# A change to a kernel

A Trainium2 kernel in raw Bass. Each change is traced through the code before it is run; then its result is given, and at the end why.

## The inputs

From the reference program:

~~~python
kernel_name = 'mk_metaformer_d2_conv_nchw256_r4_a02302'
~~~

The reference program's inputs, by name, type and shape:

~~~text
x: float32 [16, 64, 16, 16]
L0_conv_ca_w1: float32 [4, 64]
L0_conv_ca_b1: float32 [4]
L0_conv_ca_w2: float32 [64, 4]
L0_conv_ca_b2: float32 [64]
L0_conv_sa_w: float32 [1, 64, 3, 3]
L0_conv_sa_b: float32 [1]
L0_conv_tp_w1: float32 [4, 64]
L0_conv_tp_b1: float32 [4]
L0_conv_tp_w2: float32 [1, 4]
L0_conv_tp_b2: float32 [1]
L0_ffn_router_w: float32 [8, 64]
L0_ffn_w1: float32 [8, 64, 64]
L0_ffn_b1: float32 [8, 64]
L0_ffn_w2: float32 [8, 64, 64]
L0_ffn_b2: float32 [8, 64]
L1_conv_Wq: float32 [128, 64]
L1_conv_bq: float32 [128]
L1_conv_Wk: float32 [16, 64]
L1_conv_bk: float32 [16]
L1_conv_Wv: float32 [16, 64]
L1_conv_bv: float32 [16]
L1_conv_Wo: float32 [64, 128]
L1_conv_bo: float32 [64]
L1_ffn_Wr: float32 [64, 8]
L1_ffn_br: float32 [8]
L1_ffn_W1: float32 [8, 64, 64]
L1_ffn_b1: float32 [8, 64]
L1_ffn_g1: float32 [8, 64]
L1_ffn_be1: float32 [8, 64]
L1_ffn_m1: float32 [8, 64]
L1_ffn_v1: float32 [8, 64]
L1_ffn_W2: float32 [8, 64, 64]
L1_ffn_b2: float32 [8, 64]
L1_ffn_g2: float32 [8, 64]
L1_ffn_be2: float32 [8, 64]
L1_ffn_m2: float32 [8, 64]
L1_ffn_v2: float32 [8, 64]
L1_ffn_Wo: float32 [8, 64, 64]
L1_ffn_bo: float32 [8, 64]
~~~

## The kernel

This version passes the check below. Parts that the changes do not touch are left out, as marked.

~~~python
from contextlib import ExitStack
import numpy as np
import concourse.bass as bass
from concourse import mybir
F32 = mybir.dt.float32
F32R = mybir.dt.float32r
F16 = mybir.dt.float16
BF16 = mybir.dt.bfloat16
ALU = mybir.AluOpType
ACT = mybir.ActivationFunctionType
AX_X = mybir.AxisListType.X
P = 128
C = 64
B, H, W = 16, 16, 16
N = H * W
HALVES = 2
BH = B // HALVES
COLS = BH * N
Q = 512
NQ = COLS // Q
CR = 4
PARTS = 3
TAPS = 9
E = 8
PAIRS = E // 2
HEADS, KD = 8, 16
PITCH = W + 1
MAP = PITCH * (H + 1)
LEAD = PITCH + 1
FLAT = 2 * MAP
# ... lines 31 to 34 left out
POS = np.float32(QUANT) * np.float32(C * N - 1)
# ... lines 36 to 38 left out
RANK = C * N - LOW
assert C * N < 4 ** 2 * RANK
# ... lines 41 to 46 stand in the diff
LEVELS = (SPAN * SCALE / 9, SPAN * SCALE / 81)
APART = SCALE / 32
# ... lines 49 to 51 left out
GROUP = 8
# ... lines 53 to 56 left out
DVE_COLS = COLS - ACT_COLS
def weight_columns():
    return [
        ("center", P), ("mean", P), ("eps", 4), ("tap_th", 40), ("tp_b1", 1), ("tp_w2", P), ("tp_b2", 1),
# ... lines 61 to 65 left out
        ("head_mask", P),
# ... lines 67 to 69 left out
AT = {}
NCOL = 0
for _name, _n in weight_columns():
    AT[_name] = (NCOL, NCOL + _n)
    NCOL += _n
EARLY = AT["router"][0]
FIRST = AT["tap_th"][0]
def metaformer_kernel(nc, x_dram, weights_dram, out_dram):
    ctx = ExitStack()
    with ctx:
        def sb(name, shape, dt=F32):
            return ctx.enter_context(nc.sbuf_tensor(name, shape, dt))
        def sem(name):
            return ctx.enter_context(nc.semaphore(name))
        WT = sb("weights", [P, NCOL])
        def w(name, rows=slice(0, P), cols=None):
            a, b = AT[name]
            if cols is not None:
                a, b = a + cols.start, a + cols.stop
            return WT[rows, a:b]
        X = sb("x_resid", [P, COLS])
        HID = sb("hidden_of_all_tokens", [P, BH * COLS])
        QX, QT, SW, REL, AB, SQ, XC, RS = (HID[:, i * COLS:(i + 1) * COLS] for i in range(BH))
# ... lines 93 to 99 stand in the diff
        CW = sb("channel_weights", [P, BH])
        thr = sb("threshold", [P, 1])
# ... lines 102 to 110 left out
        ladder2 = sb("second_ladder", [P, BH, 8])
        sampled = sb("sample_counts", [P, 64], BF16)
        sampled2 = sb("second_sample_counts", [P, 72], BF16)
# ... lines 114 to 120 stand in the diff
        fine = sb("fine_level", [P, 1])
        base = sb("interval_base", [P, 3])
        at = sb("count_at", [P, 4])
# ... lines 124 to 130 left out
        spread = sb("kept_spread", [P, GROUP * KEPT + 2])
        less = XC[:, 0:KEPT * GROUP * KEPT].rearrange("p (i j) -> p i j", i=KEPT)
        LESS = [XC[:, at:at + BH * 4 * n].bitcast(BF16).rearrange("p (b l t) -> p b l t", b=BH, l=8) for at, n in zip((0, 512), SAMPLES)]
# ... lines 134 to 137 left out
        spread2 = sb("picked_spread", [P, 2, GROUP])
# ... lines 139 to 153 left out
        TILES = B * N // P
# ... lines 155 to 174 left out
        head_mask4 = sb("head_mask_of_4", [P, C])
# ... lines 176 to 214 left out
        PS = ctx.enter_context(nc.psum_tensor("ps", [P, 8, Q], F32))
        w_in, w2_in, late_in = sem("weights_in"), sem("weights2_in"), sem("late_weights_in")
        x_in = [sem(f"x_in{q}") for q in range(NQ)]
        xc_ready, xc_copied, sq_ready, var_ready = sem("xc_ready"), sem("xc_copied"), sem("sq_ready"), sem("var_ready")
        ln_taken, rs_ready, t_ready = sem("ln_taken"), sem("rs_ready"), sem("t_ready")
        abs_ready, q_in, rounded_ready = sem("abs_ready"), sem("quantile_in"), sem("rounded_ready")
        half_ready, bit_ready = sem("half_ready"), sem("bit_ready")
        step_ready, group_ready = sem("step_ready"), sem("group_ready")
        ladder_set, less_set, sample_set, sample_sum, under_set, ones_set = (sem(n) for n in (
            "ladder_set", "less_set", "sample_set", "sample_sum", "under_set", "ones_set"))
        tp_in, split_set = sem("tp_in"), sem("split_set")
        base_set, at_set, full_dve, full_act, full_sum, miss_set, slope_set = (sem(n) for n in (
            "base_set", "at_set", "full_dve", "full_act", "full_sum", "miss_set", "slope_set"))
        zeroed, taps_ready, taps_out, th_out, shifted_in = sem("zeroed"), sem("taps_ready"), sem("taps_out"), sem("th_out"), sem("shifted_in")
        rel_ready, rel_out, sw_ready, sw_out = sem("rel_ready"), sem("rel_out"), sem("sw_ready"), sem("sw_out")
        ca_ready, ca1_out, cw_ready = (sem(n) for n in ("ca_ready", "ca1_out", "cw_ready"))
        u_ready, comp_ready = sem("u_ready"), sem("complement_ready")
# ... lines 232 to 241 left out
        y_taken, top_used = sem("y_taken"), sem("top_used")
        kb_in, bq_in, bq_zeroed, bq_split, bq_stacked = (sem(n) for n in ("kb_in", "bq_in", "bq_zeroed", "bq_split", "bq_stacked"))
        mask4_ready = sem("mask4_ready")
# ... lines 245 to 258 left out
        low_ready, below_ready, pick_chain, pick_ready, pick_spread, branch_ready = (sem(n) for n in ("low_ready", "below_ready", "pick_chain", "pick_ready", "pick_spread", "branch_ready"))
        warm_ready = sem("warm_ready")
        x4_ready = sem("x4_ready")
        diff_ready, mask_ready, gated_ready, x1_ready = sem("diff_ready"), sem("mask_ready"), sem("gated_ready"), sem("x1_ready")
        out_done = sem("out_done")
        def cols(q, n=Q):
            return slice(q * n, (q + 1) * n)
        def maps(ap):
# ... lines 267 to 272 stand in the diff
            def __call__(self, ins):
                self.n += 1
# ... lines 275 to 278 left out
        def center_bank(n, q):
            return ((0, 1, 5, 6), (4, 5, 6, 7), (0, 1, 4, 5), (2, 2, 0, 1))[n][q]
# ... lines 281 to 284 left out
        def ln_pe_center(pe, n, q, x_wait):
            x_wait(q)
            pe.matmul(PS[:, center_bank(n, q)], w("center"), X[:, cols(q)], start=True, stop=True).then_inc(xc_ready, 1)
        def ln_pe_var(pe, n, q):
            pe.wait_ge(sq_ready, 4 * n + q + 1)
            if 4 * n + q >= 2:
                pe.wait_ge(ln_taken, 4 * n + q - (n < 3))
            pe.matmul(PS[:, var_bank(n, q)], w("mean"), SQ[:, cols(q)], start=True, stop=True).then_inc(var_ready, 1)
        def ln_pool_square(pool, n, q):
            pool.wait_ge(xc_copied, 4 * n + q + 1)
            pool.tensor_tensor(SQ[:, cols(q)], XC[:, cols(q)], XC[:, cols(q)], ALU.mult).then_inc(sq_ready, 1)
        def ln_act_rstd(act, n, q, eps_col):
            act.wait_ge(var_ready, 4 * n + q + 1)
            if n:
                act.wait_ge(t_ready, 4 * n)
            act.activation(RS[:, cols(q)], PS[:, var_bank(n, q)], ACT.Ln, bias=w("eps", cols=slice(eps_col, eps_col + 1))).then_inc(ln_taken, 1)
            act.wait_ge(ln_taken, 4 * n + q + 1)
            act.activation(RS[:, cols(q)], RS[:, cols(q)], ACT.Exp, scale=-0.5).then_inc(rs_ready, 1)
        def ln_dve_copy(dve, n, q):
            dve.wait_ge(xc_ready, 4 * n + q + 1)
            if n:
                dve.wait_ge(t_ready, 4 * n)
            dve.tensor_copy(XC[:, cols(q)], PS[:, center_bank(n, q)]).then_inc(xc_copied, 1)
        def ln_dve_scale(dve, n, q, t_free=None):
            dve.wait_ge(rs_ready, 4 * n + q + 1)
            dve.wait_ge(xc_copied, 4 * n + q + 1)
            if t_free:
                t_free(q)
            dve.tensor_tensor(T[:, cols(q)], XC[:, cols(q)], RS[:, cols(q)], ALU.mult).then_inc(t_ready, 1)
# ... lines 314 to 324 left out
        LO, HI = slice(0, C), slice(C, P)
        def keep_clock(pe, ap, bank, n):
# ... lines 327 to 333 stand in the diff
        Z_BANK = (4, 5, 6, 7)
        CB_BANK = (0, 1, 2)
# ... lines 336 to 338 left out
        TURNED = 8
# ... lines 340 to 345 left out
        def _(sp):
            x_v = x_dram.rearrange("(h b) c y x -> h c b (y x)", h=HALVES)
            sp.dma_start(WT[:, 0:FIRST], weights_dram[:, 0:FIRST]).then_inc(w_in, 16)
# ... lines 349 to 355 stand in the diff
            sp.wait_ge(rows_zeroed, 1)
            a = AT["bq"][0]
            with nc.allow_non_contiguous_dma(reason="a column of biases turned into rows"):
                for h in range(HALVES):
                    for k in range(PARTS):
                        sp.dma_start(bq_rows[C * h + k:C * h + k + 1, :], weights_dram[:, a:a + 1].rearrange("p o -> o p")).then_inc(bq_in, 16)
            sp.wait_ge(ones_set, 1)
# ... lines 363 to 373 stand in the diff
                    at = C * h + E * k
# ... lines 375 to 387 stand in the diff
                    sp.dma_start(kb4[32 * j:32 * j + 32, :], weights_dram[0:32, a:a + 1]).then_inc(kb_in, 16)
                sp.dma_start(vb[:, :], weights_dram[32:64, a:a + 1]).then_inc(kb_in, 16)
            sp.wait_ge(bq_split, 4)
            for h in range(HALVES):
                for k in range(PARTS):
                    at_row = slice(C * h + k, C * h + k + 1)
                    sp.dma_start(BQ[at_row, :], bq_parts[at_row, k]).then_inc(bq_stacked, 16)
            o_v = out_dram.rearrange("(h b) c y x -> h c b (y x)", h=HALVES)
            for u in range(NQ):
                sp.wait_ge(x4_ready, 2 * u + 2)
                for h in range(HALVES):
                    sp.dma_start(o_v[h, :, 2 * u:2 * u + 2], X[h * C:(h + 1) * C, cols(u)].rearrange("c (b n) -> c b n", n=N)).then_inc(out_done, 16)
            sp.wait_ge(out_done, 16 * HALVES * NQ)
        @block.tensor
        def _(pe):
            pe.wait_ge(warm_ready, 1)
            keep_clock(pe, XC, 7, 3)
# ... lines 405 to 424 stand in the diff
                pe.matmul(PS[:, 2, at:at + (64, 72)[n]], lhs[:, :], rhs[:, :], start=True, stop=True).then_inc(sample_sum, 1)
            def hidden_of_tokens():
                pe.wait_ge(t_ready, NQ)
                for t in range(2 * BH):
                    last = pe.matmul(PS[:, 3, cols(t // 2, 8)], T[:, cols(t, P)], w("ca_w1"), start=t % 2 == 0, stop=t % 2 == 1)
# ... lines 430 to 434 left out
                last.then_inc(ca_ready, 1)
            def channel_weights(_):
# ... lines 437 to 452 stand in the diff
                pe.wait_ge(dve_counted, r + 1)
                pe.wait_ge(act_counted, r + 1)
                pe.matmul(PS[:, 0, 0:2], group16[:, :], counts[:, :], start=True, stop=True).then_inc(counted, 1)
            def sum_full(n):
                pe.wait_ge(full_dve, n + 1)
                pe.wait_ge(full_act, n + 1)
                if n:
# ... lines 460 to 466 stand in the diff
            sample_count(0)
            hidden_of_tokens()
# ... lines 469 to 476 left out
            center_input(1)
# ... lines 478 to 485 stand in the diff
            pe.matmul(PS[:, 1, 0:GROUP * KEPT + 2], w("group"), spread[:, :], start=True, stop=True).then_inc(pick_spread, 1)
            center_input(3)
            pe.wait_ge(pick_ready, 2)
            pe.matmul(PS[:, 2, 0:2 * GROUP], w("group"), spread2[:, :, :].rearrange("p s j -> p (s j)"), start=True, stop=True).then_inc(pick_spread, 1)
            pe.wait_ge(pick_ready, 3)
# ... lines 491 to 507 left out
            def route(q):
                pe.wait_ge(t_ready, NQ + q + 1)
                if q == 2:
                    pe.wait_ge(ln_taken, 2 * NQ)
                for j in range(4 * q, 4 * q + 4):
                    for h, rows in enumerate((LO, HI)):
# ... lines 514 to 527 stand in the diff
                    pe.wait_ge(t_ready, NQ + u + 1)
                if s >= 2:
                    pe.wait_ge(gelu_done, 2 * (s - 1))
                for h, rows in enumerate((LO, HI)):
                    z = tile_of(2 * s + h, Z_BANK)
                    for e, out in ((2 * p, LO), (2 * p + 1, HI)):
                        last = pe.matmul(z[out], pair("w1", e, C, rows), T[rows, cols(u)], start=True, stop=True)
# ... lines 535 to 537 left out
            def moe_share(s):
# ... lines 539 to 543 left out
                for h, rows in enumerate((LO, HI)):
# ... lines 545 to 548 left out
                    for e, out in enumerate((LO, HI)):
                        last = pe.matmul(cb[out], SEL[rows, cols(2 * p + e, C)], CT[rows, cols(u)], start=True, stop=True)
                    last.then_inc(cb_ready, 1)
            def moe_turn(g):
# ... lines 553 to 558 left out
                bank = (CB_BANK[0], CB_BANK[2 * TURNED % 3])[g]
                for j in range(8):
                    last = pe.transpose(PS[:, bank].bitcast(BF16)[:, cols(j, P)], combine3[:, 16 * g + 2 * j:16 * g + 2 * j + 2].rearrange("p t s -> p (t s)"), ident16[:, :])
                last.then_inc(ct_ready, 1)
            def moe_bias(u):
                if u:
                    pe.wait_ge(y_taken, (0, 1, 1, 2)[u])
                if u == 2:
                    pe.wait_ge(gelu_done, 2 * STEPS - 3)
                for k in range(PARTS):
                    for h, out in enumerate((LO, HI)):
                        pe.matmul(PS[out, Y_BANK[u]], B2[:, k, cols(h, C)], CT[:, cols(u)], start=k == 0, stop=False)
            def moe_down(s):
# ... lines 572 to 575 left out
                for h, out in enumerate((LO, HI)):
# ... lines 577 to 579 left out
            pe.wait_ge(xc_copied, 2 * NQ)
            moe_up(0)
            route(1)
            moe_up(1)
            route(2)
            moe_up(2)
            route(3)
# ... lines 587 to 599 left out
                if s == TURNED - 2:
                    moe_turn(1)
# ... lines 602 to 612 stand in the diff
                if u >= 2:
                    pe.wait_ge(q_copied, 4 * u - 6)
                for h, rows in enumerate((LO, HI)):
                    pe.matmul(PS[:, query_bank(2 * u + h)].rearrange("p (k c) -> p k c", c=P), ones16[rows, :], BQ[rows, :].unsqueeze(1).to_broadcast([C, 4, P]),
                              start=True, stop=False, skip_group_check=True)
                for k in range(4):
                    for h, rows in enumerate((LO, HI)):
                        last = pe.matmul(PS[:, query_bank(2 * u + h), cols(k, P)], T[rows, cols(4 * u + k, P)], w("wq", rows, cols(h, P)),
                                         start=False, stop=True, skip_group_check=True)
# ... lines 622 to 628 left out
            def attend(u):
# ... lines 630 to 632 left out
                for b in range(2):
                    for h in range(HALVES):
                        last = pe.matmul(PS[cols(h, C), 6 + u % 2, cols(b, N)], MB[:, h, 2 * u + b], QS[:, (2 * u + h) % 4, cols(b, N)], start=True, stop=True)
                last.then_inc(a_ready, 1)
            pe.wait_ge(bq_stacked, 16 * HALVES * PARTS)
            for q in range(NQ):
                pe.wait_ge(t_ready, 2 * NQ + q + 1)
                if q == 0:
                    pe.wait_ge(xc_copied, 2 * NQ + 2)
# ... lines 642 to 736 left out
            def f_mid(s):
# ... lines 738 to 747 left out
                pe.matmul(zc[LO], w2[HI], hc[HI], start=True, stop=True).then_inc(z2_ready, 1)
            def f_down(s):
# ... lines 750 to 754 left out
                first, final = p == 0, p == PAIRS - 1
# ... lines 756 to 759 left out
                pe.matmul(y2[LO], pair("f_wo", p, C, HI), HW[HI, c], start=first, stop=final).then_inc(wo_done, 1)
# ... lines 761 to 776 left out
            def f_bias_spread():
                pe.wait_ge(ft_out, 1)
                pe.matmul(PS[:, Z2_BANK[2], 0:N], f_bias[:, :], fT[:, :], start=True, stop=True).then_inc(fb_ready, 1)
            pe.wait_ge(ln_taken, 4 * NQ)
            pe.wait_ge(xc_copied, 4 * NQ)
# ... lines 782 to 807 left out
        def _(act):
            x_v = x_dram.rearrange("(h b) c y x -> h c b (y x)", h=HALVES)
            for q in range(NQ):
                act.dma_start(X[C:P, cols(q)].rearrange("c (b n) -> c b n", n=N), x_v[1, :, 2 * q:2 * q + 2]).then_inc(x_in[q], 16)
            act.preload_act_table_set("natural_log_exp_and_others")
            act.wait_ge(w_in, 16)
            for q in range(NQ + 1):
                if q < NQ:
                    ln_act_rstd(act, 0, q, 0)
# ... lines 817 to 829 stand in the diff
            def channel_hidden(_):
                act.wait_ge(ca_ready, 2)
                act.activation(ca_h[:, :], PS[0:8, 3, 64:64 + BH], ACT.Relu, bias=w("ca_b1", slice(0, 8)), scale=1.0 / N).then_inc(ca1_out, 1)
            def channel_weights(_):
                act.wait_ge(ca_ready, 3)
                act.activation(CW[:, :], PS[:, 3, 72:72 + BH], ACT.Sigmoid, bias=w("ca_b2")).then_inc(cw_ready, 1)
            def spatial_weights(q):
                act.wait_ge(sw_ready, q + 1)
                act.activation(SW[:, cols(q)], PS[:, SW_BANK[q % 3]], ACT.Sigmoid, bias=w("sa_b")).then_inc(sw_out, 1)
            act.wait_ge(var_ready, NQ)
            def count_below_act(r0):
                r = r0 if isinstance(r0, int) else act.snap(r0)
                act.wait_ge(thr_ready, r + 1)
                with nc.allow_low_precision(reason="whole numbers up to 2048"):
                    act.activation(SQ[:, 0:ACT_COLS], QT[:, DVE_COLS:COLS], ACT.Sigmoid, bias=thr[:, 0:1], scale=-1.0,
                                   accum_out=counts[:, 1:2]).then_inc(act_counted, 1)
            def full_below(n):
# ... lines 847 to 849 left out
                first = DVE_COLS if n else 0
                with nc.allow_low_precision(reason="whole numbers up to 2048"):
                    act.activation(SQ[:, 0:COLS - first], QT[:, first:COLS], ACT.Sigmoid, bias=at[:, n + 1:n + 2], scale=-1.0,
# ... lines 853 to 856 left out
            act.activation(pooled[:, :], PS[:, 3, 0:BH * 8], ACT.Copy).then_inc(ca1_out, 1)
# ... lines 858 to 866 left out
            act.activation(SQ[:, :], QT[:, :], ACT.Sigmoid, bias=low[:, 0:1], scale=-1.0,
                           accum_out=spread[:, GROUP * KEPT:GROUP * KEPT + 1]).then_inc(below_ready, 1)
# ... lines 869 to 879 left out
            for q in range(NQ):
                act.wait_ge(diff_ready, 2 * q + 2)
                act.activation(AB[:, cols(q)], AB[:, cols(q)], ACT.Sigmoid, scale=10.0 / SCALE).then_inc(mask_ready, 1)
            act.preload_act_table_set("natural_log_exp_and_others")
            act.wait_ge(below_ready, 1)
            act.wait_ge(late_in, 16)
            act.activation(bn_a[:, :], w("bn_v"), ACT.Ln, bias=w("eps", cols=slice(2, 3))).then_inc(bn_rs, 1)
# ... lines 887 to 890 left out
            def moe_gelu(s):
                p = s % PAIRS
                act.wait_ge(z_ready, s + 1)
                for t in (2 * s, 2 * s + 1):
                    act.activation(HID[:, cols(t)], tile_of(t, Z_BANK), ACT.Gelu, bias=w("b1", cols=slice(p, p + 1))).then_inc(gelu_done, 1)
# ... lines 896 to 949 left out
            act.activation(CTX[:, :], PS[0:32, 2, 0:N], ACT.Identity, bias=vb[:, 0:1]).then_inc(cx_out, 1)
# ... lines 951 to 973 left out
            def f_h1(s):
# ... lines 975 to 980 left out
                for t in (2 * s, 2 * s + 1):
                    act.activation(h1_tile(t), tile_of(t, Z1_BANK), ACT.Relu, bias=bn_c[:, p:p + 1], scale=bn_a[:, p:p + 1]).then_inc(h1_ready, 1)
# ... lines 983 to 988 left out
            for g in (1, 3):
                act.wait_ge(fb_ready, (2, 5)[g // 2])
                act.activation(FW[:, 2 * g:2 * g + 2], PS[:, Y2_BANK[1]].rearrange("p (g n) -> p g n", g=2), ACT.Copy).then_inc(fw_act, 1)
                if g == 1:
                    act.wait_ge(fb_ready, 3)
                    act.activation(FB[:, :], PS[:, Z2_BANK[2], 0:N], ACT.Copy).then_inc(fb_out, 1)
# ... lines 995 to 998 left out
        def _(dve):
            dve.memset(XC[:, 0:Q], 0.0).then_inc(warm_ready, 1)
            dve.memset(step[:, :], SEARCH).then_inc(chain_v, 1)
            dve.memset(thr[:, :], SEARCH / 2 - STEP / 2).then_inc(thr_ready, 1)
            dve.memset(TP[:, :], 0.0).then_inc(ones_set, 1)
# ... lines 1004 to 1006 left out
            for h, rows in enumerate((LO, HI)):
                dve.memset(half_b[rows, cols(h, C)], 1.0).then_inc(ones_set, 1)
                dve.memset(to_layout[rows, :].rearrange("p (b h j) -> p b h j", h=HALVES, j=GROUP)[:, :, h], 1.0).then_inc(ones_set, 1)
# ... lines 1010 to 1016 left out
            dve.wait_ge(t_ready, NQ)
            dve.wait_ge(sq_ready, NQ)
            dve.wait_ge(ladder_set, 2)
            def by_level(ap, n, t):
                return ap.unsqueeze(2).to_broadcast([P, n, 8, t])
            def by_sample(ap, n, t):
                return ap.unsqueeze(3).to_broadcast([P, n, 8, t])
            AB_B = AB.rearrange("p (b n) -> p b n", b=BH)
# ... lines 1025 to 1031 stand in the diff
                dve.tensor_reduce(sampled[:, :], LESS[0].rearrange("p b l t -> p (b l) t"), AX_X, ALU.add).then_inc(sample_set, 1)
            dve.wait_ge(sample_sum, 1)
            dve.tensor_scalar(under[:, :, :], PS[:, 2, 256:320].rearrange("p (b l) -> p b l", b=BH), QUANT * C * SAMPLES[0], None, ALU.is_lt).then_inc(under_set, 1)
            dve.wait_ge(under_set, 1)
            dve.tensor_reduce(coarse[:, :], under[:, :, :], AX_X, ALU.add).then_inc(under_set, 1)
            dve.wait_ge(under_set, 2)
            dve.scalar_tensor_tensor(ladder2[:, :, :], coarse[:, :].unsqueeze(2).to_broadcast([P, BH, 8]), LEVELS[0],
# ... lines 1039 to 1045 stand in the diff
                dve.tensor_reduce(sampled2[:, 0:64], LESS[1].rearrange("p b l t -> p (b l) t"), AX_X, ALU.add).then_inc(sample_set, 1)
            dve.wait_ge(q_in, 16 * BH)
            dve.tensor_scalar(QT[:, :], QT[:, :], TOP, TOP, ALU.add, ALU.subtract).then_inc(rounded_ready, 1)
            dve.wait_ge(w2_in, 16)
            dve.wait_ge(sample_sum, 2)
            dve.scalar_tensor_tensor(under2[:, 0:64].rearrange("p (b l) -> p b l", b=BH), PS[:, 2, 320:384].rearrange("p (b l) -> p b l", b=BH), QUANT * C * SAMPLES[1],
                                     w("gt_sel").unsqueeze(2).to_broadcast([P, BH, 8]), ALU.is_lt, ALU.mult).then_inc(under_set, 1)
# ... lines 1053 to 1056 left out
            for k in range(2):
                dve.tensor_scalar(at[:, k:k + 1], fine[:, :], LEVELS[1], LEVELS[1] / 2 + (2 * k - 1) * APART, ALU.mult, ALU.add).then_inc(at_set, 1)
            def full_below(n):
# ... lines 1060 to 1063 left out
                with nc.allow_low_precision(reason="whole numbers up to 2048"):
                    dve.tensor_scalar(XC[:, 0:last], QT[:, 0:last], at[:, t:t + 1], None, ALU.is_lt, ALU.add,
# ... lines 1066 to 1079 left out
            dve.tensor_scalar(at[:, 2:3], miss[:, 0:1], slope[:, 2:3], at[:, 0:1], ALU.mult, ALU.add).then_inc(at_set, 1)
# ... lines 1081 to 1086 left out
            dve.tensor_scalar(at[:, 3:4], miss[:, 1:2], slope[:, 2:3], at[:, 2:3], ALU.mult, ALU.add).then_inc(at_set, 1)
# ... lines 1088 to 1107 left out
            def set_bit(n):
                dve.wait_ge(counted, n)
                dve.tensor_scalar(bit[:, :], PS[:, 0, 0:1], PS[:, 0, 1:2], C * N - RANK + 0.5, ALU.add, ALU.is_lt).then_inc(bit_ready, 1)
# ... lines 1111 to 1131 left out
            dve.tensor_tensor(spread[:, 0:GROUP * KEPT].rearrange("p (g k) -> p g k", k=KEPT), w("mask8").unsqueeze(2).to_broadcast([P, GROUP, KEPT]),
                              kept[:, :].unsqueeze(1).to_broadcast([P, GROUP, KEPT]), ALU.mult).then_inc(pick_ready, 1)
# ... lines 1134 to 1146 left out
            dve.tensor_tensor(spread2[:, :, :], w("mask8").unsqueeze(1).to_broadcast([P, 2, GROUP]),
                              picked1[:, :].unsqueeze(2).to_broadcast([P, 2, GROUP]), ALU.mult).then_inc(pick_ready, 1)
# ... lines 1149 to 1154 left out
            dve.scalar_tensor_tensor(fail[:, :], both[:, 1:2], TOP, fail0[:, :], ALU.is_ge, ALU.add).then_inc(pick_ready, 1)
# ... lines 1156 to 1162 left out
            with dve.If(dve.value_load(fail_int[0:1, 0:1], min_val=0, max_val=P * P) > 0):
# ... lines 1164 to 1166 left out
                dve.tensor_scalar(XC[:, :], QT[:, :], thr[:, 0:1], None, ALU.is_gt).then_inc(chain_v, 1)
                dve.wait_ge(chain_v, 2)
                dve.tensor_scalar(QX[:, :], QT[:, :], -1.0, TOP, ALU.mult, ALU.add).then_inc(comp_ready, 1)
# ... lines 1170 to 1179 left out
                dve.tensor_scalar(flag[:, :], PS[:, 0, 1:2], C * N - RANK + 1.5, None, ALU.is_lt).then_inc(chain_v, 1)
# ... lines 1181 to 1189 left out
            dve.wait_ge(gt_spread, 1)
            dve.tensor_scalar(neg_gt[:, :], PS[:, 2, 0:BH], -1.0, None, ALU.mult).then_inc(top_used, 1)
# ... lines 1192 to 1198 stand in the diff
                        c = cols(b, N)
# ... lines 1200 to 1205 stand in the diff
            T16 = TILES // 2
            def by_token(ap, g, n=E):
# ... lines 1208 to 1258 left out
            def shares_out(g):
                dve.wait_ge(ct_ready, g + 1)
                bank = (CB_BANK[0], CB_BANK[2 * TURNED % 3])[g]
                dve.tensor_copy(CT[:, cols(g, 1024)], PS[:, bank].bitcast(BF16)).then_inc(ct_out, 1)
# ... lines 1263 to 1404 left out
            def f_scale(s):
# ... lines 1406 to 1409 left out
                for t, e in ((2 * s, 2 * p), (2 * s + 1, 2 * p + 1)):
                    dve.scalar_tensor_tensor(HW[:, t % PAIRS].rearrange("p (b n) -> p b n", n=N), tile_of(t, Z2_BANK).rearrange("p (b n) -> p b n", n=N),
                                             neg_c2[:, e:e + 1], FW[:, e].unsqueeze(1).to_broadcast([P, 2, N]), ALU.max, ALU.mult).then_inc(hw_ready, 1)
# ... lines 1413 to 1427 left out
            dve.tensor_copy(fT3[:, :], PS[0:PARTS * E, 5].bitcast(BF16)[:, 0:N]).then_inc(t3_out, 1)
            dve.wait_ge(ft_ready, 1)
            dve.tensor_copy(fT[:, :], PS[0:E, Z2_BANK[2], 0:N]).then_inc(ft_out, 1)
# ... lines 1431 to 1441 left out
        def _(pool):
            pool.memset(PADDED[:, :], 0.0).then_inc(zeroed, 1)
            pool.memset(SHIFTED[:, :], 0.0).then_inc(zeroed, 1)
            pool.memset(bq_rows[:, :], 0.0).then_inc(bq_zeroed, 1)
            pool.wait_ge(bq_zeroed, 1)
            pool.memset(rows32[:, :], 0.0).then_inc(rows_zeroed, 1)
# ... lines 1448 to 1467 stand in the diff
            b2_rows = rows32[:, E * C:]
            pool.tensor_copy(ident16[:, :], w("ident"))
            pool.tensor_tensor(half_ident[:, :], w("ident", cols=LO), w("ident", cols=HI), ALU.add)
# ... lines 1471 to 1473 left out
            pool.tensor_tensor(b2_rest[:, :], b2_rows, B2[:, 0], ALU.subtract).then_inc(parts_chain, 1)
            pool.wait_ge(parts_chain, 2)
# ... lines 1476 to 1483 stand in the diff
            pool.wait_ge(bq_split, 1)
# ... lines 1485 to 1490 left out
            pool.wait_ge(t_ready, NQ)
            for q in range(NQ):
                pool.tensor_tensor(U[:, cols(q)].rearrange("p (b n) -> p b n", n=N), T[:, cols(q)].rearrange("p (b n) -> p b n", n=N),
                                   CW[:, 2 * q:2 * q + 2].unsqueeze(2).to_broadcast([P, 2, N]), ALU.mult).then_inc(chain_g, 1)
# ... lines 1495 to 1500 stand in the diff
            pool.wait_ge(bn_rs, 2)
# ... lines 1502 to 1506 left out
            pool.tensor_tensor(bn_c[:, :], bn_c[:, :], bn_a[:, :], ALU.mult).then_inc(bn_chain, 1)
            pool.wait_ge(bn_chain, 4)
            pool.tensor_tensor(bn_c[:, :], bn_c[:, :], w("bn_be"), ALU.add).then_inc(bn_chain, 1)
            pool.tensor_scalar(a2_diag[:, :, :], a2_diag[:, :, :], float(C), 0.0, ALU.mult, ALU.add).then_inc(diag_ready, 1)
            pool.memset(c2_rows[:, :, :], 0.0).then_inc(zeroed, 1)
            pool.wait_ge(t_ready, 2 * NQ)
            for u in range(NQ):
                pool.wait_ge(hs_ready, 2 * PAIRS * u + 1)
                for b in (2 * u, 2 * u + 1):
                    pool.tensor_tensor(X[:, cols(b, N)], X[:, cols(b, N)], U[:, cols(b, N)], ALU.add).then_inc(x1_ready, 1)
                    pool.wait_ge(x1_ready, b + 1)
                    last = pool.tensor_tensor(X[:, cols(b, N)], X[:, cols(b, N)], T[:, cols(b, N)], ALU.add)
# ... lines 1519 to 1541 left out
            pool.wait_ge(xc_ready, 4 * NQ)
            for b in range(BH):
                pool.tensor_tensor(X[:, cols(b, N)], X[:, cols(b, N)], FB[:, :], ALU.add).then_inc(bias_added, 1)
def pack_weights(v):
    a = np.zeros((P, NCOL), np.float32)
    def put(name, rows, value, cols=slice(None)):
# ... lines 1548 to 1559 left out
    for h, rows in enumerate(half):
# ... lines 1561 to 1581 left out
        for part, (k_w, k_b) in enumerate((("L1_conv_Wk", "L1_conv_bk"), ("L1_conv_Wv", "L1_conv_bv"))):
            at = slice((2 * part + h) * KD, (2 * part + h + 1) * KD)
# ... lines 1584 to 1602 left out
        rows = half[e % 2]
# ... lines 1604 to 1617 left out
~~~

## The check

Each version is built for the chip and then run in the instruction-level simulator with its race detector on. The run must end, and the outputs must be finite and agree with the reference within bounds. A version can fail by a data race, a semaphore race, a deadlock, NaN or inf, wrong values, a read of memory that it has not written, or a refusal by the build. The simulator fills memory that was never written with NaN and refuses most reads of bytes that still belong to an earlier tile. The race detector takes semaphore waits and drains, with what follows from them, as order. Queue order serves between TensorE's matmuls and transposes, except in the row-tile case below; on another engine it does not order a compute instruction's write after an earlier compute instruction's read, whatever the distance. It also counts as data races, when nothing orders them, two engines on one PSUM bank and 32-partition quadrant, reads included; two matmuls from different row tiles of one tiling mode into one bank and quadrant; and two Pool instructions in which different Q7 cores both read or both write the same 16 partitions, the cores being counted from each operand's start partition. A wait on an engine's compute instruction covers its earlier compute instructions. Most reads of SBUF or PSUM bytes last written under another tensor's name are refused, padding included.

## Change 1, to the kernel above

~~~diff
--- before.py
+++ after.py
@@ -41,6 +41,7 @@
 SEARCH = TOP / 2
 SEARCH_BITS = 22
 SAMPLES = (8, 16)
+SAMPLE_AT = (8 * W + 4, 7 * W)
 TAP_ROWS = 16
 SPAN = 2.625
 assert 1 - QUANT > 1 / SPAN ** 2
@@ -93,7 +94,7 @@
         T = sb("x_normed", [P, COLS])
         PADDED = sb("taps_padded", [P, FLAT + 2 * LEAD])
         SHIFTED = sb("taps_shifted", [P, FLAT])
-        TH = sb("threshold_hidden", [P, Q])
+        TH = sb("threshold_hidden", [P, 2, Q])
         U = sb("gated_x", [P, COLS])
         pooled = sb("hidden_by_token", [P, BH * 8])
         ca_h = sb("channel_hidden", [8, BH])
@@ -114,7 +115,7 @@
         under = sb("sample_under", [P, BH, 8])
         under2 = sb("second_sample_under", [P, 72])
         coarse = sb("coarse_level", [P, BH])
-        TAP_W = sb("tap_weights", [P, 2, 32])
+        TAP_W = sb("tap_weights", [P, 3 * 32])
         TP = sb("threshold_weights", [P, 1 + P])
         parity = sb("half_parity", [P, 6])
         TAP_SUM = sb("tap_sum_of_4", [P, P])
@@ -267,6 +268,9 @@
             return ap.rearrange("p (b y x) -> p b y x", b=2, y=H)
         def padded_maps(ap):
             return ap.rearrange("p (b y x) -> p b y x", b=2, x=PITCH)[:, :, 0:H, 0:W]
+        def to_search_layout(b):
+            g = b * HALVES * GROUP
+            return QT[g:g + HALVES * GROUP, :].rearrange("j (c n) -> j c n", c=C // GROUP), AB[:, b * N:(b + 1) * N]
         class Chain:
             def __init__(self, eng, s):
                 self.eng, self.s, self.n = eng, s, 0
@@ -327,7 +331,8 @@
             for _ in range(n):
                 pe.matmul(PS[:, bank, 0:N], ap[:, 0:P], ap[:, 0:N], start=True, stop=True)
         WARM = 6
-        TAP_BANK, TH_BANK = 4, 5
+        TAP_BANK = (4, 4, 5, 5)
+        TAP_ROW, TH_ROW = (0, 64, 32, 96), (32, 96, 0, 64)
         REL_BANK = (6, 7, 0, 1)
         SW_BANK = (0, 1, 3)
         LOGIT_BANK = ((0, 1), (3, 2))
@@ -349,7 +354,6 @@
             for q in range(NQ):
                 sp.dma_start(X[0:C, cols(q)].rearrange("c (b n) -> c b n", n=N), x_v[0, :, 2 * q:2 * q + 2]).then_inc(x_in[q], 16)
             sp.dma_start(WT[:, FIRST:EARLY], weights_dram[:, FIRST:EARLY]).then_inc(w2_in, 16)
-            sp.dma_start(WT[:, EARLY:NCOL], weights_dram[:, EARLY:NCOL]).then_inc(late_in, 16)
             a, b = AT["f_wo"]
             for own, other in ((LO, HI), (HI, LO)):
                 sp.dma_start(wo_other[own, :], weights_dram[other, a:b]).then_inc(wo_in, 16)
@@ -363,11 +367,10 @@
             a = AT["tp_b1"][0]
             for q in range(NQ):
                 sp.dma_start(TP[32 * q:32 * q + 8, :], weights_dram[32:40, a:a + 1 + P]).then_inc(tp_in, 16)
-            for b in range(BH):
+            for b in range(BH - 1):
                 if b % 2 == 0:
                     sp.wait_ge(abs_ready, b // 2 + 1)
-                g = b * HALVES * GROUP
-                sp.dma_start(QT[g:g + HALVES * GROUP, :].rearrange("j (c n) -> j c n", c=C // GROUP), AB[:, b * N:(b + 1) * N]).then_inc(q_in, 16)
+                sp.dma_start(*to_search_layout(b)).then_inc(q_in, 16)
             a, b = AT["sel"][0], AT["b2"][0]
             for h in range(HALVES):
                 for k in range(PARTS):
@@ -375,13 +378,14 @@
                     sp.dma_start(rows32[at:at + E, 0:E * C], weights_dram[0:E, a:a + E * C]).then_inc(parts_in, 16)
                     sp.dma_start(rows32[at:at + E, E * C + h * C:E * C + (h + 1) * C],
                                  weights_dram[16 * h:16 * h + E, b + h * C:b + (h + 1) * C]).then_inc(parts_in, 16)
-            sp.wait_ge(taps_out, 1)
+            sp.wait_ge(taps_out, NQ)
             sp.wait_ge(zeroed, 2)
             for dy in range(3):
                 for dx in range(3):
                     tap = 3 * dy + dx
                     off = LEAD + (dy - 1) * PITCH + dx - 1
                     sp.dma_start(SHIFTED[tap:P:TAP_ROWS, :], PADDED[tap:P:TAP_ROWS, off:off + FLAT]).then_inc(shifted_in, 16)
+            sp.dma_start(WT[:, EARLY:NCOL], weights_dram[:, EARLY:NCOL]).then_inc(late_in, 16)
             a = AT["kv_bias"][0]
             with nc.allow_non_contiguous_dma(reason="a column of biases"):
                 for j in range(4):
@@ -405,20 +409,16 @@
             pe.wait_ge(w_in, 16)
             for q in range(3):
                 ln_pe_center(pe, 0, q, lambda q: pe.wait_ge(x_in[q], 32))
-            for q in range(NQ + 3):
-                if 1 <= q <= NQ:
-                    ln_pe_var(pe, 0, q - 1)
-                if q == 1:
-                    ln_pe_center(pe, 0, 3, lambda q: pe.wait_ge(x_in[q], 32))
-                if q == 3:
-                    pe.wait_ge(w2_in, 16)
-                if q >= 3:
-                    pe.wait_ge(xc_copied, NQ)
-                    pe.wait_ge(t_ready, q - 2)
-                    if q == 3:
-                        pe.wait_ge(split_set, 3)
-                    for k, bank in enumerate((TAP_BANK, TH_BANK)):
-                        pe.matmul(PS[cols(q - 3, 32), bank], TAP_W[:, k], T[:, cols(q - 3)], start=True, stop=True).then_inc(taps_ready, 1)
+            ln_pe_var(pe, 0, 0)
+            ln_pe_center(pe, 0, 3, lambda q: pe.wait_ge(x_in[q], 32))
+            for q in range(1, NQ):
+                ln_pe_var(pe, 0, q)
+            pe.wait_ge(w2_in, 16)
+            pe.wait_ge(split_set, 4)
+            pe.wait_ge(xc_copied, NQ)
+            for q in range(NQ):
+                pe.wait_ge(t_ready, q + 1)
+                pe.matmul(PS[cols(q % 2, C), TAP_BANK[q]], TAP_W[:, 32 * (q // 2):32 * (q // 2) + C], T[:, cols(q)], start=True, stop=True).then_inc(taps_ready, 1)
             def sample_count(n):
                 pe.wait_ge(sample_set, n + 1)
                 lhs, rhs, at = ((half_b, sampled, 256), (to_layout, sampled2, 320))[n]
@@ -437,16 +437,17 @@
                 pe.wait_ge(ca1_out, 2)
                 pe.matmul(PS[:, 3, 72:72 + BH], w("ca_w2", slice(0, 8)), ca_h[:, :], start=True, stop=True).then_inc(ca_ready, 1)
             def relative_thresholds():
-                pe.wait_ge(th_out, 1)
+                pe.wait_ge(th_out, 2)
                 pe.wait_ge(xc_copied, NQ)
                 pe.wait_ge(tp_in, 16 * NQ)
                 for q in range(NQ):
-                    pe.matmul(PS[:, REL_BANK[q]], TP[cols(q, 32), 1:1 + P], TH[cols(q, 32), :], start=True, stop=True).then_inc(rel_ready, 1)
+                    rows = slice(TH_ROW[q], TH_ROW[q] + 32)
+                    pe.matmul(PS[:, REL_BANK[q]], TP[rows, 1:1 + P], TH[rows, q // 2], start=True, stop=True).then_inc(rel_ready, 1)
             def spatial_weights(q):
                 pe.wait_ge(shifted_in, 16 * TAPS)
-                pe.wait_ge(split_set, 6)
+                pe.wait_ge(split_set, 7)
                 pe.wait_ge(*((rel_out, 3), (rel_out, 4), (cw_ready, 1), (sw_out, 1))[q])
-                rows = cols(q, 32)
+                rows = slice(TAP_ROW[q], TAP_ROW[q] + 32)
                 pe.matmul(maps(PS[:, SW_BANK[q % 3]]), TAP_SUM[rows, :], padded_maps(SHIFTED[rows, :]),
                           start=True, stop=True).then_inc(sw_ready, 1)
             def sum_counts(r):
@@ -460,7 +461,7 @@
                     pe.wait_ge(miss_set, n)
                 pe.matmul(PS[:, 2, 2:4], group16[:, :], counts[:, :], start=True, stop=True).then_inc(full_sum, 1)
             def center_input(q):
-                pe.wait_ge(*((taps_out, 1), (th_out, 1), (rel_out, 1), (rel_out, 2))[q])
+                pe.wait_ge(*((taps_out, 2), (taps_out, 4), (rel_out, 1), (rel_out, 2))[q])
                 pe.matmul(PS[:, center_bank(1, q)], w("center"), X[:, cols(q)], start=True, stop=False, skip_group_check=True)
             pe.wait_ge(ones_set, 7)
             pe.wait_ge(ln_taken, NQ)
@@ -478,8 +479,8 @@
             sum_full(2)
             for q in range(3):
                 spatial_weights(q)
+            spatial_weights(3)
             center_input(2)
-            spatial_weights(3)
             pe.wait_ge(pick_ready, 1)
             pe.wait_ge(below_ready, 1)
             pe.wait_ge(sw_out, 2)
@@ -514,14 +515,13 @@
                         last = pe.matmul(PS[:, LOGIT_BANK[q // 2][h], cols(j % 8, E)], T[rows, cols(j, P)], w("router", rows), start=True, stop=True)
                 last.then_inc(logits_ready, 1)
             pe.wait_ge(late_in, 16)
-            for q in range(NQ + 1):
-                if q < NQ:
-                    pe.wait_ge(gated_ready, q + 1)
-                    pe.matmul(PS[:, center_bank(1, q)], w("center"), U[:, cols(q)], start=False, stop=True, skip_group_check=True).then_inc(xc_ready, 1)
-                if q == NQ:
-                    route(0)
-                if q >= 1:
-                    ln_pe_var(pe, 1, q - 1)
+            for q in range(NQ):
+                pe.wait_ge(gated_ready, q + 1)
+                pe.matmul(PS[:, center_bank(1, q)], w("center"), U[:, cols(q)], start=False, stop=True, skip_group_check=True).then_inc(xc_ready, 1)
+            for q in range(NQ - 1):
+                ln_pe_var(pe, 1, q)
+            route(0)
+            ln_pe_var(pe, 1, NQ - 1)
             def moe_up(s):
                 u, p = s // PAIRS, s % PAIRS
                 if p == 0:
@@ -602,11 +602,10 @@
             pe.wait_ge(gelu_done, 2 * STEPS)
             pe.wait_ge(diag_ready, 1)
             pe.matmul(PS[:, 6, 0:PAIRS * C], w("mean"), a2_diag[:, :, :].rearrange("p g c -> p (g c)"), start=True, stop=True).then_inc(a2_ready, 1)
-            for q in range(NQ + 1):
-                if q < NQ:
-                    ln_pe_center(pe, 2, q, lambda q: pe.wait_ge(y_taken, q + 1))
-                if q >= 1:
-                    ln_pe_var(pe, 2, q - 1)
+            for q in range(NQ):
+                ln_pe_center(pe, 2, q, lambda q: pe.wait_ge(y_taken, q + 1))
+            for q in range(NQ):
+                ln_pe_var(pe, 2, q)
             def queries(u):
                 if u == 1:
                     pe.wait_ge(xc_copied, 3 * NQ)
@@ -817,13 +816,18 @@
                 if q >= 1:
                     act.wait_ge(t_ready, q)
                     act.activation(AB[:, cols(q - 1)], T[:, cols(q - 1)], ACT.Abs, scale=SCALE).then_inc(abs_ready, 1)
+            act.wait_ge(abs_ready, NQ)
+            act.dma_start(*to_search_layout(BH - 1)).then_inc(q_in, 16)
             act.preload_act_table(ACT.Sigmoid)
             act.wait_ge(w2_in, 16)
             act.wait_ge(zeroed, 1)
-            act.wait_ge(taps_ready, 2 * NQ)
             act.wait_ge(tp_in, 16 * NQ)
-            act.activation(padded_maps(PADDED[:, LEAD:LEAD + FLAT]), maps(PS[:, TAP_BANK]), ACT.Copy).then_inc(taps_out, 1)
-            act.activation(TH[:, :], PS[:, TH_BANK], ACT.Relu, bias=TP[:, 0:1]).then_inc(th_out, 1)
+            for k in range(2):
+                act.wait_ge(taps_ready, 2 * k + 2)
+                act.activation(TH[:, k], PS[:, TAP_BANK[2 * k]], ACT.Relu, bias=TP[:, 0:1]).then_inc(th_out, 1)
+            for q in range(NQ):
+                rows = slice(TAP_ROW[q], TAP_ROW[q] + 32)
+                act.activation(padded_maps(PADDED[rows, LEAD:LEAD + FLAT]), maps(PS[rows, TAP_BANK[q]]), ACT.Copy).then_inc(taps_out, 1)
             def relative_threshold(q):
                 act.wait_ge(rel_ready, q + 1)
                 act.activation(REL[:, cols(q)], PS[:, REL_BANK[q]], ACT.Sigmoid, bias=w("tp_b2")).then_inc(rel_out, 1)
@@ -1025,7 +1029,7 @@
             for first, last in ((0, 6), (6, BH)):
                 n, t = last - first, SAMPLES[0]
                 dve.wait_ge(abs_ready, last // 2)
-                dve.tensor_tensor(LESS[0][:, first:last], by_level(AB_B[:, first:last, 0:N:34], n, t),
+                dve.tensor_tensor(LESS[0][:, first:last], by_level(AB_B[:, first:last, SAMPLE_AT[0]:SAMPLE_AT[0] + t], n, t),
                                   by_sample(ladder[:, 0].unsqueeze(1).to_broadcast([P, n, 8]), n, t), ALU.is_lt).then_inc(less_set, 1)
             dve.wait_ge(less_set, 2)
             with nc.allow_low_precision(reason="whole numbers up to 8"):
@@ -1039,7 +1043,7 @@
                                      ladder[:, 1].unsqueeze(1).to_broadcast([P, BH, 8]), ALU.mult, ALU.add).then_inc(ladder_set, 1)
             dve.tensor_copy(sampled2[:, 64:72], coarse[:, :]).then_inc(under_set, 1)
             dve.wait_ge(ladder_set, 3)
-            dve.tensor_tensor(LESS[1], by_level(AB_B[:, :, 0:N:17], BH, SAMPLES[1]), by_sample(ladder2[:, :, :], BH, SAMPLES[1]), ALU.is_lt).then_inc(less_set, 1)
+            dve.tensor_tensor(LESS[1], by_level(AB_B[:, :, SAMPLE_AT[1]:SAMPLE_AT[1] + SAMPLES[1]], BH, SAMPLES[1]), by_sample(ladder2[:, :, :], BH, SAMPLES[1]), ALU.is_lt).then_inc(less_set, 1)
             dve.wait_ge(less_set, 3)
             dve.wait_ge(under_set, 3)
             with nc.allow_low_precision(reason="whole numbers up to 16"):
@@ -1192,7 +1196,6 @@
             dve.wait_ge(top_used, 1)
             dve.wait_ge(rel_out, NQ)
             dve.wait_ge(q_in, 16 * BH)
-            dve.wait_ge(u_ready, NQ)
             for q in range(NQ + 1):
                 if q < NQ:
                     for b in (2 * q, 2 * q + 1):
@@ -1200,6 +1203,7 @@
                         dve.scalar_tensor_tensor(AB[:, c], REL[:, c], neg_gt[:, b:b + 1], AB[:, c], ALU.mult, ALU.add).then_inc(diff_ready, 1)
                 if q >= 1:
                     dve.wait_ge(mask_ready, q)
+                    dve.wait_ge(u_ready, q)
                     dve.tensor_tensor(U[:, cols(q - 1)], U[:, cols(q - 1)], AB[:, cols(q - 1)], ALU.mult).then_inc(gated_ready, 1)
             ln_dve(dve, 1)
             top = pick
@@ -1448,20 +1452,21 @@
             pool.memset(combine3[:, :, :], 0.0).then_inc(zeroed, 1)
             pool.memset(ones16[:, :], 1.0).then_inc(bq_zeroed, 1)
             pool.memset(BQ[:, :], 0.0).then_inc(bq_zeroed, 1)
-            pool.memset(TAP_W[:, :, :], 0.0).then_inc(split_set, 1)
+            pool.memset(TAP_W[:, :], 0.0).then_inc(split_set, 1)
             for q in range(NQ):
                 ln_pool_square(pool, 0, q)
                 if q == 1:
                     pool.wait_ge(w2_in, 16)
                     pool.wait_ge(split_set, 1)
-                    pool.tensor_copy(TAP_W[:, 0].rearrange("p (h r) -> p h r", h=HALVES)[:, :, 0:TAPS],
-                                     w("tap_th", cols=slice(0, HALVES * TAPS)).rearrange("p (h r) -> p h r", h=HALVES)).then_inc(split_set, 1)
-                    pool.tensor_copy(TAP_W[:, 1, 0:8], w("tap_th", cols=slice(32, 40))).then_inc(split_set, 1)
+                    for at in (0, 64):
+                        pool.tensor_copy(TAP_W[:, at:at + 32].rearrange("p (h r) -> p h r", h=HALVES)[:, :, 0:TAPS],
+                                         w("tap_th", cols=slice(0, HALVES * TAPS)).rearrange("p (h r) -> p h r", h=HALVES)).then_inc(split_set, 1)
+                    pool.tensor_copy(TAP_W[:, 32:40], w("tap_th", cols=slice(32, 40))).then_inc(split_set, 1)
             of_image = w("gt_sel").rearrange("p (g h) -> p g h", h=HALVES)
             pool.tensor_tensor(parity[:, 0:4].rearrange("p (g h) -> p g h", h=HALVES), of_image[:, 0:2], of_image[:, 2:4], ALU.add).then_inc(split_set, 1)
-            pool.wait_ge(split_set, 4)
+            pool.wait_ge(split_set, 5)
             pool.tensor_tensor(parity[:, 4:6], parity[:, 0:2], parity[:, 2:4], ALU.add).then_inc(split_set, 1)
-            pool.wait_ge(split_set, 5)
+            pool.wait_ge(split_set, 6)
             pool.tensor_copy(TAP_SUM[:, :].rearrange("p (h c) -> p h c", h=HALVES), parity[:, 4:6].unsqueeze(2).to_broadcast([P, HALVES, C])).then_inc(split_set, 1)
             pool.tensor_copy(group16[:, :], w("group")).then_inc(group_ready, 1)
             pool.wait_ge(parts_in, 16 * 2 * HALVES * PARTS)
@@ -1476,8 +1481,6 @@
             pool.tensor_copy(B2[:, 1], b2_rest[:, :]).then_inc(parts_chain, 1)
             pool.wait_ge(parts_chain, 3)
             pool.tensor_tensor(B2[:, 2], b2_rest[:, :], B2[:, 1], ALU.subtract).then_inc(parts_ready, 1)
-            pool.wait_ge(late_in, 16)
-            pool.tensor_tensor(head_mask4[:, :], w("head_mask", cols=LO), w("head_mask", cols=HI), ALU.add).then_inc(mask4_ready, 1)
             pool.wait_ge(bq_in, 16 * HALVES * PARTS)
             pool.wait_ge(bq_zeroed, 3)
             pool.tensor_copy(bq_parts[:, 0], bq_rows[:, :]).then_inc(bq_split, 1)
@@ -1495,6 +1498,10 @@
             for q in range(NQ):
                 pool.wait_ge(chain_g, q + 1)
                 pool.wait_ge(sw_out, q + 1)
+                if q == 0:
+                    pool.wait_ge(pick_chain, 2)
+                if q == 2:
+                    pool.wait_ge(pick_ready, 3)
                 pool.tensor_tensor(U[:, cols(q)], U[:, cols(q)], SW[:, cols(q)], ALU.mult).then_inc(u_ready, 1)
             for q in range(NQ):
                 ln_pool_square(pool, 1, q)
~~~

### Trace

1. The hunks in order.
 - Adds `SAMPLE_AT`. `TH` becomes [P, 2, Q] and `TAP_W` becomes [P, 96]. Adds the helper `to_search_layout`.
 - `TAP_BANK` becomes (4, 4, 5, 5), with new `TAP_ROW` and `TH_ROW`.
 - SP: the `late_in` load moves behind the shifts, image 7 leaves the loop, and the wait becomes `taps_out` 4.
 - PE: first norm and tap matmuls regrouped. New rows and counts in `relative_thresholds`, `spatial_weights` and `center_input`. `spatial_weights(3)` precedes `center_input(2)`. The norm 1 and 2 loops are split.
 - ACT: issues one search DMA, two `TH` activations and four tap copies.
 - DVE: contiguous samples, and a per-q `u_ready` wait.
 - Pool: `TAP_W` fill and `split_set` counts. The `late_in` wait and the `head_mask4` write go away. New waits on `pick_chain` and `pick_ready`.

2. Tap layout. `TAP_W` holds taps at 0:32, threshold at 32:64 and taps at 64:96. For q=0 the lhs is 0:64 and the output is bank 4 rows 0-63: taps at 0, threshold at 32. For q=1 rows 64 and 96 receive them. For q=2 the lhs is 32:96 into bank 5: threshold at 0, taps at 32. For q=3, threshold is at 64 and taps at 96. This equals `TAP_ROW` = (0, 64, 32, 96) and `TH_ROW` = (32, 96, 0, 64). Each bank is written on all 128 rows before ACT reads it at `taps_ready` 2 or 4. Columns 40:64 stay zero from the memset.

3. `split_set`: memset gives 1, the two tap copies 2 and 3, the threshold copy 4, parity 5 and 6, and `TAP_SUM` 7. PE waits for 4 and 7, and Pool waits for 5 and 6. All agree.

4. Could bank 4 or 5 be shared by two engines? ACT reads bank 4 at `taps_ready` 2 while PE writes bank 5, which is a different bank. `center_input(0)` writes bank 4 after `taps_out` 2. That follows both row copies and, on ACT, the `TH` activations, since a wait on an engine's compute instruction covers its earlier compute instructions. `center_input(1)` writes bank 5 after `taps_out` 4. Bank 5 also held the first norm's q=2 result; `xc_copied` NQ precedes the taps. Closed.

5. `TH` reads: q=0 takes rows 32-63 of plane 0, q=3 takes rows 64-95 of plane 1. `TP` holds the same weights in each 32-row block, and the wait `th_out` 2 covers both planes. The row tiles write distinct banks 6, 7, 0, 1. `spatial_weights(3)` returns to bank 0 from row tile 96, after row tile 0 wrote it for q=0. Its wait on `sw_out` 1 puts ACT's read of the first result between them.

6. Search DMA. Images 0-6 from SP give 112 and image 7 from ACT gives 16, total 128 = 16 * BH. Both printed waits ask for the full 128. ACT waits on `abs_ready` 4, after its own four Abs writes. Destination rows 112-127 of `QT` are disjoint from the others.

7. Samples. `SAMPLE_AT` is (132, 112), so the slices are 132:140 and 112:128, lengths 8 and 16, the same counts as strides 34 and 17. Every column lies below N = 256, and the `abs_ready` waits precede the reads. The estimates change, but the targets QUANT * C * SAMPLES do not, and an exact branch under `dve.If` remains for a miss.

8. The moved `u_ready`: at q=1 the wait is 1 and the product touches U[0:512]; at q=4 the wait is 4 for the last slice. Pool increments after each slice, so each product sees its data. Could Pool's new waits close a cycle? `pick_ready` 3 comes from DVE's picking, which precedes the mask loop. The first printed `u_ready` wait is in that loop. No printed pick line waits for U.

9. Norm 1. Centers need `gated_ready` 1 to 4, all produced before `ln_dve(dve, 1)`. `route(0)` waits for `t_ready` 5, reachable from var(1,0), already issued. var(1,2) waits for `ln_taken` 5, also from var(1,0). Norm 2 needs `y_taken` up to 4 before any var; the printed lines give y no dependence on norm 2. No cycle shows.

10. `late_in`. SP now reaches this load after `taps_out` 4, `zeroed` 2 and nine shift DMA issues; none of these needs a late weight in the printed lines. Pool lost its own wait. Its printed late read, `w("bn_be")`, follows `bn_rs` 2, and ACT's Ln behind that semaphore follows `act.wait_ge(late_in, 16)`. Closed for that read.

11. The other half of the removed pair was `pool.tensor_tensor(head_mask4[:, :], w("head_mask", cols=LO), w("head_mask", cols=HI), ALU.add).then_inc(mask4_ready, 1)`. Is it added again later? The last Pool hunk adds only the two pick waits. After it the printed line is `pool.wait_ge(bn_rs, 2)`, and unprinted lines are unchanged. The line offset fits: old 1476 is new 1481, the hunk loses two lines, and old 1495 is new 1498. No later hunk exists to carry it.

12. What remains: the allocation `head_mask4 = sb("head_mask_of_4", [P, C])` and `mask4_ready = sem("mask4_ready")`. After the change no printed instruction writes the tensor or increments the semaphore, so the count stays at 0. The consumer is left out, presumably in the attention section between `MB` and the keys. It is unchanged, so a `wait_ge(mask4_ready, 1)` there can never be met, and its engine stops before masking. `attend` needs `MB`, so the output stores behind `x4_ready` would stop too. A consumer without such a wait would read unwritten bytes, but the dedicated semaphore makes the wait far more likely.

13. Weighing. Tap layout, counts, banks and DMA totals hold. The one fault is the lost sole visible producer of `mask4_ready`, and it holds on every schedule if the unprinted wait exists. The forecast is a hang in the attention phase. A never-written read ranks second. If the tensor had no consumer, the riskiest access would be ACT's tap reads of banks 4 and 5, closed by `taps_ready` 2 and 4.

Verdict before the run: it deadlocks (chance of passing: 7 in 100).

### Result

The version deadlocked.

~~~text
DeadlockException: Deadlock detected!
simulate(): machine quiescent with 59 timeline(s) still parked — deadlock:
  core 0 I-120: parked on SemWait { wait: SyncWait { sync_type: semaphore, id: 250, ant_name: Some("x4_ready"), wait_mode: sem_ge_imm, wait_value: Some(2), wait_reg: None }, receive_overhead_ns: 0 }
  core 0 I-1461: parked on SemWait { wait: SyncWait { sync_type: semaphore, id: 208, ant_name: Some("mb_ready"), wait_mode: sem_ge_imm, wait_value: Some(1), wait_reg: None }, receive_overhead_ns: 8 }
  core 0 I-2131: parked on SemWait { wait: SyncWait { sync_type: semaphore, id: 183, ant_name: Some("mask4_ready"), wait_mode: sem_ge_imm, wait_value: Some(1), wait_reg: None }, receive_overhead_ns: 7 }
  core 0 I-2458: parked on SemWait { wait: SyncWait { sync_type: semaphore, id: 200, ant_name: Some("qrec_ready"), wait_mode: sem_ge_imm, wait_value: Some(3), wait_reg: None }, receive_overhead_ns: 35 }
[cut]
~~~

## Trying a fix

Steps 11 and 12 found this fault: the message, printed only in part, parks I-2131 on `mask4_ready` at least 1, while `mb_ready`, `qrec_ready` and `x4_ready` likely wait behind it. Pool must write `head_mask4` after `late_in` 16; after the norm 1 squares keeps the early chain free.

~~~diff
--- before.py
+++ after.py
@@ -1506,4 +1506,6 @@
             for q in range(NQ):
                 ln_pool_square(pool, 1, q)
+            pool.wait_ge(late_in, 16)
+            pool.tensor_tensor(head_mask4[:, :], w("head_mask", cols=LO), w("head_mask", cols=HI), ALU.add).then_inc(mask4_ready, 1)
             pool.wait_ge(bn_rs, 2)
             pool.tensor_tensor(bn_a[:, :], bn_a[:, :], w("bn_g"), ALU.mult).then_inc(bn_chain, 1)
~~~

The count reaches 1 again, after the mask is written from landed weights. The late load depends on taps and shifts, which need only earlier Pool work, so the wait closes no cycle. The write spans all partitions from partition 0, as before. Two risks remain: a left-out Pool line that relied on the earlier `late_in` wait, and a fault in the attention or feed-forward phases that the hang hid. Both seem small. Chance of passing: 89 in 100.

The patched version passed the check.

The run confirms that the missing producer was the fault, and the patch cures it, though it was not run on a chip. The forecast's "need only earlier Pool work" is too narrow: the late load also follows ACT's `taps_out` increments and other engines' signals. How the other parked waits hang on the mask was a guess at left-out lines. Behind `pool.wait_ge(bn_rs, 2)` the pair should serve too. Pool's batch-norm work now comes behind the mask.

## Why change 1 failed

A wait for at least 1 can be met only if some instruction raises that semaphore, and a deleted instruction takes its `then_inc` with it. Before the change the pair stood behind the `parts_ready` increment on Pool, so the wait on `late_in`, the write and the increment came in one place.

A wait on a semaphore that nothing raises is unsatisfiable on a chip as well. The Trainium skill's page on debugging hangs lists unsatisfiable semaphore waits among the causes of hangs.

The trace in hindsight. The trace's forecast was right, and steps 11 and 12 decided it. Step 12 rested on left-out lines for the consumer; the message confirms that the wait exists, and the passing run of the patched version confirms that nothing else in the change fails the check. The row layout in step 2 and the counts in step 3 recount correctly. Steps 8 and 9, which also rested partly on left-out lines, are borne out as to deadlock: the patched version runs to its end with the moved waits in place.

To carry over. When a change removes or moves a block in raw Bass, list every `then_inc` inside it and check, for each wait that remains on its semaphore, that the increments which can run before that wait is met still reach its count.
